# A change to a kernel

A Trainium2 kernel in raw Bass. Each change is traced through the code before it is run; then its result is given, and at the end why.

## The inputs

From the reference program:

~~~python
kernel_name = 'mk_conv_seq_d2_conv_nchw256_r4_32205c'
_drawn_inputs = setup_inputs
def setup_inputs(seed: int=0):
    np.random.seed(seed)
    _w = jnp.asarray
    def _rec_inputs():
        import jax
        import jax.numpy as jnp
        _gk = jax.random.key(seed)
        x = -0.000125 + 0.9999 * jax.random.normal(jax.random.fold_in(_gk, 1), (8, 64, 32, 32), jnp.float32)
        return x
    x = _rec_inputs()
    def _L0_conv_setup():
        import jax, jax.numpy as jnp
        import numpy as np
        HEADS = 8
        DIM_HEAD = 32
        EPS = 1e-05
        key = jax.random.key(seed)
        ks = jax.random.split(key, 4)
        dim = 64
        hidden = HEADS * DIM_HEAD
        x = jax.random.normal(ks[0], (8, dim, 32, 32), dtype=jnp.float32)
        g = jnp.ones((1, dim, 1, 1), jnp.float32)
        b = jnp.zeros((1, dim, 1, 1), jnp.float32)
        w_qkv = jax.random.normal(ks[1], (3 * hidden, dim), dtype=jnp.float32) * dim ** (-0.5)
        w_out = jax.random.normal(ks[2], (dim, hidden), dtype=jnp.float32) * hidden ** (-0.5)
        b_out = jnp.zeros((dim,), jnp.float32)
        return {'x': x, 'g': g, 'b': b, 'w_qkv': w_qkv, 'w_out': w_out, 'b_out': b_out}
    _L0_conv_all = _L0_conv_setup()
    _L0_conv_in = {k: v for k, v in _L0_conv_all.items() if k in ('g', 'b', 'w_qkv', 'w_out', 'b_out')}
    del _L0_conv_all
    def _L1_conv_setup():
        import jax, jax.numpy as jnp
        import numpy as np
        from jax import lax
        BN_EPS = 1e-05
        key = jax.random.key(seed)
        k1, k2 = jax.random.split(key)
        B, C, H, Wd = (32, 64, 56, 56)
        x = jax.random.normal(k1, (B, C, H, Wd), dtype=jnp.float32)
        W = jax.random.normal(k2, (C, C, 3, 3), dtype=jnp.float32) * 0.05
        gamma = jnp.ones((C,), dtype=jnp.float32)
        beta = jnp.zeros((C,), dtype=jnp.float32)
        return {'x': x, 'W': W, 'gamma': gamma, 'beta': beta}
    _L1_conv_all = _L1_conv_setup()
    _L1_conv_in = {k: v for k, v in _L1_conv_all.items() if k in ('W', 'gamma', 'beta')}
    del _L1_conv_all
    return {'x': x, 'L0_conv_g': _L0_conv_in['g'], 'L0_conv_b': _L0_conv_in['b'], 'L0_conv_w_qkv': _L0_conv_in['w_qkv'], 'L0_conv_w_out': _L0_conv_in['w_out'], 'L0_conv_b_out': _L0_conv_in['b_out'], 'L1_conv_W': _L1_conv_in['W'], 'L1_conv_gamma': _L1_conv_in['gamma'], 'L1_conv_beta': _L1_conv_in['beta']}
def setup_inputs(seed=0):
    import zlib
    import numpy as np
    out = dict(_drawn_inputs(seed))
    spreads = {'L0_conv_g': (1.0, 0.2),
     'L0_conv_b': (0.0, 0.1),
     'L0_conv_b_out': (0.0, 0.1),
     'L1_conv_gamma': (1.0, 0.2),
     'L1_conv_beta': (0.0, 0.1)}
    factors = {}
    for name, (base, spread) in spreads.items():
        noise = np.random.default_rng([zlib.crc32(name.encode()), seed]).standard_normal(out[name].shape)
        drawn = base * np.exp(spread * noise) if base else spread * noise
        out[name] = jnp.asarray(drawn.astype(out[name].dtype))
    for name, factor in factors.items():
        out[name] = (out[name] * factor).astype(out[name].dtype)
    return out
~~~

## The kernel

This version passes the check below. Parts that the changes do not touch are left out, as marked.

~~~python
import concourse.bass as bass
from concourse import mybir
from contextlib import ExitStack
def attention_then_binary_conv(nc, x, ln_g, ln_b, w_qkv, w_out, b_out, conv_w, bn_gamma, bn_beta, out):
    f32, bf16, f16 = mybir.dt.float32, mybir.dt.bfloat16, mybir.dt.float16
    ALU, ACT, AX = mybir.AluOpType, mybir.ActivationFunctionType, mybir.AxisListType
    B, C, H, W = x.shape
    P = 128
    N = H * W
    HID = w_out.shape[1]
    DH = 32
    HEADS = HID // DH
    NT = HID // P
    HPT = P // DH
    PAIRS = B // 2
    BANK = 512
    HALVES = N // BANK
    UNITS = PAIRS * HALVES
    CH = N // P
    CPB = CH // HALVES
    GROUPS = CH // 2
    TAPS = conv_w.shape[2] * conv_w.shape[3]
    ROWS = H // HALVES
    SCALE = float(DH) ** -0.5
    LN_EPS = BN_EPS = 1e-5
    LAST = B - 1
# ... lines 27 to 36 stand in the diff
    two = range(2)
    with ExitStack() as ctx:
        def sb(name, shape, dt=f32):
            return ctx.enter_context(nc.sbuf_tensor(name, shape, dt))
        def sem(name):
            return ctx.enter_context(nc.semaphore(name))
        ident = sb("ident", [P, P])
# ... lines 44 to 46 left out
        fold = sb("fold", [P, 2, C])
        fold_neg = sb("fold_neg", [P, 2, C])
        unfold = sb("unfold", [P, P])
# ... lines 50 to 52 left out
        head_mask = sb("head_mask", [P, HPT])
        t_mask = sb("t_mask", [C, 2, C])
        t_keys = sb("t_keys", [C, 2, C])
        t_all = sb("t_all", [C, 2, C])
        w_in = sb("w_in", [P, 3 * NT, C])
        wo_in = sb("wo_in", [C, HID])
        wc_in = sb("wc_in", [C, 2, C * TAPS])
        vec_rows = sb("vec_rows", [5, 2, C])
        vec = sb("vec", [P, 7])
        G_, B_, BO_, GA_, BE_, X1_, OUT_ = range(7)
        w_t = sb("w_t", [C, 3 * HID])
        wqv = sb("wqv", [P, 2 * NT, P])
        wk_hi = sb("wk_hi", [P, HID], bf16)
        wk_lo = sb("wk_lo", [P, HID], bf16)
        wk_max = sb("wk_max", [P, 2, HID], bf16)
        wo_heads = sb("wo_heads", [P, NT, HPT, C])
        u_all = sb("u_all", [P, HEADS, UZ])
        wc_flat = sb("wc_flat", [P, TAPS, C], bf16)
        wc_t = sb("wc_t", [P, 2, 6, C], bf16)
# ... lines 72 to 78 left out
        S = sb("S", [P, B, N], bf16)
        XT = sb("XT", [P, B, CH, 2, C], bf16)
        mx = sb("mx", [P, 2, NT], bf16)
        E = sb("E", [P, 2, CH, HID])
        e_lo = sb("e_lo", [P, 2, CH, HID], bf16)
        PT = sb("PT", [P, NT, P])
        rz = sb("rz", [P, NT])
        R = sb("R", [P, NT, 2, C])
        MM = sb("MM", [P, B, 2, C], bf16)
        SG = sb("SG", [P, B, H + 2, W + 2], bf16)
        Y = sb("Y", [P, N], f16)
        ST = sb("ST", [P, PAIRS, HALVES, 6])
        MV = sb("MV", [P, 2])
        bn = sb("bn", [P, 5])
        BN_SPREAD, BN_LN, BN_INV, BN_SCALE, BN_SHIFT = (slice(i, i + 1) for i in range(5))
        ps = ctx.enter_context(nc.psum_tensor("ps", [P, 8, BANK], f32))
# ... lines 95 to 107 stand in the diff
        m_ps = ps[:, 7, BANK // 2:BANK // 2 + P]
        f_ps = [banks(0), banks(2)]
        c_ps = [banks(4), banks(6), banks(0), banks(2)]
        fs_ps = ps[:, 4, 0:3]
        x_loaded = [sem(f"x_loaded{n}") for n in range(PAIRS + 1)]
        w_loaded, wo_loaded, wc_loaded = sem("w_loaded"), sem("wo_loaded"), sem("wc_loaded")
        vec_loaded, vec_ready = sem("vec_loaded"), sem("vec_ready")
        ident_zeroed, ident_ready, mats_ready = sem("ident_zeroed"), sem("ident_ready"), sem("mats_ready")
        dve_const, cst_ready, mask_ready = sem("dve_const"), sem("cst_ready"), sem("mask_ready")
        wct_zeroed, sg_zeroed = sem("wct_zeroed"), sem("sg_zeroed")
        wt_done, wt_ready, t_built = sem("wt_done"), sem("wt_ready"), sem("t_built")
        wvo_done, wo_ready, wv_ready = sem("wvo_done"), sem("wo_ready"), sem("wv_ready")
        wk_done, wkh_ready, wkl_ready, wkm_ready = sem("wk_done"), sem("wkh_ready"), sem("wkl_ready"), sem("wkm_ready")
        wqv_done, wqv_ready, u_done, u_ready, uz_ready = (
            sem("wqv_done"), sem("wqv_ready"), sem("u_done"), sem("u_ready"), sem("uz_ready"))
        ct_done, ct_kept, wct_ready = sem("ct_done"), sem("ct_kept"), sem("wct_ready")
        centered, squared, var_done, lnv_ready, rstd_ready = (
            sem("centered"), sem("squared"), sem("var_done"), sem("lnv_ready"), sem("rstd_ready"))
        scaled, hi_ready, lo_ready, xt_done = sem("scaled"), sem("hi_ready"), sem("lo_ready"), sem("xt_done")
        stacked = [sem(f"stacked{q}") for q in range(PAIRS)]
        xt_kept = [sem(f"xt_kept{s}") for s in two]
        xt_zeroed = sem("xt_zeroed")
        k_ready = [sem(f"k_ready{t}") for t in range(NT)]
        max_ready = [sem(f"max_ready{t}") for t in range(NT)]
        row_done, row_ready = sem("row_done"), sem("row_ready")
        kt_ready, exp_ready, elo_ready = sem("kt_ready"), sem("exp_ready"), sem("elo_ready")
# ... lines 134 to 146 left out
        def _(sp):
# ... lines 148 to 170 left out
            for n, (q, part) in enumerate(OUT_PARTS):
                by_pool = n in POOL_PARTS
                sp.wait_ge(o_pool if by_pool else o_dve, sum((m in POOL_PARTS) == by_pool for m in range(n + 1)))
                sp.dma_start(out_d[q, :, part], XN[:, q, part]).then_inc(stored, 16)
            sp.wait_ge(stored, 16 * len(OUT_PARTS))
        @block.gpsimd
        def _(pool):
            nc.gpsimd.memset(ident[:], 0.0).then_inc(ident_zeroed, 1)
            pool.wait_ge(ident_zeroed, 1)
            nc.gpsimd.affine_select(out=ident[:], in_=ident[:], compare_op=ALU.not_equal, fill=1.0, base=0,
# ... lines 181 to 184 left out
            nc.gpsimd.memset(wc_t[:], 0.0).then_inc(wct_zeroed, 1)
            pool.wait_ge(wkh_ready, 1)
            for s in two:
                nc.gpsimd.tensor_copy(wk_max[:, s, :], wk_hi[:]).then_inc(wkm_ready, 1)
            for q in range(PAIRS):
# ... lines 190 to 207 stand in the diff
                nc.gpsimd.tensor_tensor(XN[:, q, part], XN[:, q, part], X[:, q, part], ALU.add).then_inc(o_pool, 1)
        @block.scalar
        def _(act):
            act.dma_start(w_in[:], w_d).then_inc(w_loaded, 16)
            act.dma_start(wo_in[:], w_out).then_inc(wo_loaded, 16)
            act.dma_start(wc_in[:], conv_w.rearrange("o i h w -> o (i h w)").unsqueeze(1)
                          .broadcast_to([C, 2, C * TAPS])).then_inc(wc_loaded, 16)
            nc.scalar.preload_act_table_set("natural_log_exp_and_others")
            def square(n):
                act.wait_ge(centered, n + 1)
                if n >= 2:
                    act.wait_ge(var_done, n - 1)
                nc.scalar.activation(sq[:, n % 2, :], pc[n % PC], ACT.Square).then_inc(squared, 1)
            def inverse_std(n):
                act.wait_ge(var_done, n + 1)
                nc.scalar.activation(lnv[:, n % 2, :], pv[n % 2], ACT.Ln, bias=eps[:, 0:1]).then_inc(lnv_ready, 1)
                act.wait_ge(lnv_ready, n + 1)
                if n >= 2:
                    act.wait_ge(scaled, n - 1)
                nc.scalar.activation(rstd[:, n % 2, :], lnv[:, n % 2, :], ACT.Exp, scale=-0.5).then_inc(rstd_ready, 1)
            def keep_xt(n):
                q, h = n // HALVES, n % HALVES
                act.wait_ge(xt_done, n + 1)
                nc.scalar.copy(XT[:, 2 * q:2 * q + 2, h * CPB:(h + 1) * CPB].rearrange("p b k e c -> p (k e) b c"),
                               xt_ps[n % 2].rearrange("p (k b c) -> p k b c", b=2, c=C)).then_inc(xt_kept[n % 2], 1)
            def row(b):
                act.wait_ge(row_done, b + 1)
                act.wait_ge(wkm_ready, 2)
                nc.scalar.activation(wk_max[0:1, b % 2, :], row_ps, ACT.Copy, scale=-1.0 if b % 2 else 1.0
                                     ).then_inc(row_ready, 1)
# ... lines 238 to 271 stand in the diff
                    act.wait_ge(d_done, b - 1)
                nc.scalar.activation(E[:, b % 2, 2 * g:2 * g + 2, :].rearrange("p k j -> p (k j)"), kt_ps[g % 2],
                                     ACT.Exp).then_inc(exp_ready, 1)
            def keep_pt(b):
                act.wait_ge(d_done, b + 1)
                if b:
                    act.wait_ge(r_done, b)
                nc.scalar.copy(PT[:].rearrange("p t c -> p (t c)"), d_ps).then_inc(pt_ready, 1)
            def scale_r(b):
                act.wait_ge(rz_ready, b + 1)
                if b >= 2:
                    act.wait_ge(m_done, b // 2)
                for t in range(NT):
                    nc.scalar.activation(R[:, t, b % 2, :], r_ps[:, t, 0:C], ACT.Copy, scale=rz[:, t:t + 1]
                                         ).then_inc(r_ready, 1)
            for b in range(B):
# ... lines 288 to 300 stand in the diff
                half = slice(d * C, d * C + C)
                nc.scalar.activation(SG[half, 2 * q + d, 1:H + 1, 1:W + 1],
                                     X[half, q, :].rearrange("p (h w) -> p h w", h=H), ACT.Sign,
                                     bias=vec[half, X1_:X1_ + 1]).then_inc(sg_ready, 1)
            def keep_y(h):
                act.wait_ge(conv_done, h + 1)
                nc.scalar.copy(Y[:, h * BANK:(h + 1) * BANK], c_ps[0][:, h * BANK:(h + 1) * BANK]).then_inc(y_ready, 1)
            act.wait_ge(vec_ready, 2)
            keep_pt(LAST - 1)
            signs(0, 0)
            scale_r(LAST - 1)
            signs(0, 1)
            keep_pt(LAST)
            signs(1, 0)
            scale_r(LAST)
            signs(1, 1)
            for d in two:
# ... lines 318 to 320 left out
            for d in two:
# ... lines 322 to 327 left out
            nc.scalar.activation(bn[:, BN_INV], bn[:, BN_LN], ACT.Exp, scale=-0.5).then_inc(bn_act, 1)
            act.wait_ge(affine_ready, 1)
            for q, part in OUT_PARTS:
                src = Y[:, part] if q == 0 else c_ps[q][:, part]
                nc.scalar.activation(XN[:, q, part], src, ACT.Identity, bias=bn[:, BN_SHIFT], scale=bn[:, BN_SCALE]
                                     ).then_inc(t_ready, 1)
        @block.vector
        def _(dve):
            nc.vector.memset(mean_mat[:], 0.0).then_inc(mats_ready, 1)
            nc.vector.memset(eps[:], LN_EPS).then_inc(dve_const, 1)
            dve.wait_ge(mats_ready, 1)
            for d in two:
                nc.vector.memset(mean_mat[d * C:d * C + C, d * C:d * C + C], 1.0 / C).then_inc(mats_ready, 1)
            dve.wait_ge(ident_ready, 1)
# ... lines 342 to 355 stand in the diff
            dve.wait_ge(cst_ready, 2)
            for row in (0, C):
                nc.vector.memset(cst[row:row + 1, 0:1], 0.0).then_inc(cst_ready, 1)
                nc.vector.memset(cst[row:row + 1, 1:2], -1.0).then_inc(cst_ready, 1)
            nc.vector.memset(cst[C:C + 1, 2:3], 0.0).then_inc(cst_ready, 1)
# ... lines 361 to 363 left out
            for g in range(HPT):
                nc.vector.memset(head_mask[g * DH:(g + 1) * DH, g:g + 1], 1.0).then_inc(mask_ready, 1)
            for d in two:
                nc.vector.tensor_copy(t_mask[:, d, :], ident[0:C, 0:C]).then_inc(mask_ready, 1)
            dve.wait_ge(mask_ready, 1 + HPT + 2)
            nc.vector.memset(t_mask[0:1], -1.0).then_inc(mask_ready, 1)
            dve.wait_ge(mask_ready, 1 + HPT + 3)
            nc.vector.memset(t_mask[0:1, :, 0:1], 0.0).then_inc(mask_ready, 1)
            nc.vector.memset(u_all[:, :, C:UZ], 0.0).then_inc(uz_ready, 1)
# ... lines 373 to 382 stand in the diff
            nc.vector.tensor_scalar(t_all[:], t_mask[:], vec[0:C, G_:G_ + 1], None, ALU.mult).then_inc(t_built, 1)
# ... lines 384 to 398 stand in the diff
                dve.wait_ge(rstd_ready, n + 1)
                nc.vector.tensor_tensor(XN[:, q, part], pc[n % PC], rstd[:, n % 2, :], ALU.mult).then_inc(scaled, 1)
            def split_x(n):
                q, h = n // HALVES, n % HALVES
                part = slice(h * BANK, (h + 1) * BANK)
                dve.wait_ge(scaled, n + 1)
                if n == 0:
                    dve.wait_ge(cst_ready, 8)
                if n >= 4:
                    dve.wait_ge(xt_done, n - 3)
                    dve.wait_ge(stacked[q - 2], 64)
                nc.vector.tensor_scalar(x_hi[:, q % 2, part], XN[:, q, part], gate, const_hi, ALU.mult, ALU.add
                                        ).then_inc(hi_ready, 1)
                dve.wait_ge(hi_ready, n + 1)
                nc.vector.scalar_tensor_tensor(x_lo[:, q % 2, part], XN[:, q, part], gate,
                                               x_hi[:, q % 2, part], op0=ALU.mult, op1=ALU.subtract
                                               ).then_inc(lo_ready, 1)
            def keep_xt(n):
                q, h = n // HALVES, n % HALVES
                dve.wait_ge(xt_done, n + 1)
                nc.vector.tensor_copy(XT[:, 2 * q:2 * q + 2, h * CPB:(h + 1) * CPB]
                                      .rearrange("p b k e c -> p (k e) b c"),
                                      xt_ps[n % 2].rearrange("p (k b c) -> p k b c", b=2, c=C)
                                      ).then_inc(xt_kept[n % 2], 1)
            def row_max(b, t):
                dve.wait_ge(k_ready[t], b + 1)
# ... lines 425 to 445 stand in the diff
                    dve.wait_ge(d_done, b - 1)
                half = slice(h * CPB, (h + 1) * CPB)
                e = E[:, b % 2, half, :].rearrange("p k j -> p (k j)")
                nc.vector.tensor_tensor(e_lo[:, b % 2, half, :].rearrange("p k j -> p (k j)"), e,
                                        e.bitcast(bf16)[:, 1::2], ALU.subtract).then_inc(elo_ready, 1)
            def reciprocal_z(b):
                dve.wait_ge(r_done, b + 1)
                if b:
                    dve.wait_ge(r_ready, b * 2)
                nc.vector.reciprocal(rz[:].unsqueeze(2), r_ps[:, :, C:UZ]).then_inc(rz_ready, 1)
            def split_m(q):
                dve.wait_ge(m_done, q + 1)
                for d in two:
                    m = m_ps[:, d * C:(d + 1) * C]
                    nc.vector.tensor_scalar(MM[:, 2 * q + d, 0, :], m, mask_of[d], None, ALU.mult).then_inc(mm_hi, 1)
                    dve.wait_ge(mm_hi, 2 * q + d + 1)
                    nc.vector.scalar_tensor_tensor(MM[:, 2 * q + d, 1, :], m, mask_of[d], MM[:, 2 * q + d, 0, :],
                                                   op0=ALU.mult, op1=ALU.subtract).then_inc(mm_ready, 1)
            def add_input(q):
                dve.wait_ge(f_done[q % 2], q // 2 + 1)
                nc.vector.scalar_tensor_tensor(X[:, q, :], XN[:, q, :], vec[:, G_:G_ + 1], f_ps[q % 2],
                                               op0=ALU.mult, op1=ALU.add).then_inc(x1_ready, 1)
            def statistics(q, h):
                part = slice(h * BANK, (h + 1) * BANK)
                if q == 0:
                    dve.wait_ge(y_ready, h + 1)
                else:
                    dve.wait_ge(conv_done, HALVES * q + h + 1)
                nc.vector.bn_stats(ST[:, q, h, :], Y[:, part] if q == 0 else c_ps[q][:, part]).then_inc(st_ready, 1)
            for b in range(B):
# ... lines 476 to 490 stand in the diff
            add_input(1)
            add_input(2)
            reciprocal_z(LAST)
            split_m(3)
            add_input(3)
# ... lines 496 to 501 left out
            nc.vector.tensor_tensor(bn[:, BN_SCALE], bn[:, BN_INV], vec[:, GA_:GA_ + 1], ALU.mult
                                    ).then_inc(scale_ready, 1)
            dve.wait_ge(scale_ready, 1)
            nc.vector.scalar_tensor_tensor(bn[:, BN_SHIFT], fs_ps[:, 0:1], bn[:, BN_SCALE], vec[:, OUT_:OUT_ + 1],
                                           op0=ALU.mult, op1=ALU.add).then_inc(affine_ready, 1)
            for n, (q, part) in enumerate(OUT_PARTS):
                if n not in POOL_PARTS:
                    dve.wait_ge(t_ready, n + 1)
                    nc.vector.tensor_tensor(XN[:, q, part], XN[:, q, part], X[:, q, part], ALU.add
                                            ).then_inc(o_dve, 1)
        @block.tensor
        def _(pe):
            def center(n):
                q, h = n // HALVES, n % HALVES
                pe.wait_ge(x_loaded[n if q == 0 else q + 1], 16)
                if n >= PC:
                    pe.wait_ge(scaled, n - PC + 1)
                nc.tensor.matmul(pc[n % PC], center_mat[:], X[:, q, h * BANK:(h + 1) * BANK], start=True, stop=True
                                 ).then_inc(centered, 1)
            def variance(n):
                pe.wait_ge(squared, n + 1)
                if n >= 2:
                    pe.wait_ge(lnv_ready, n - 1)
                nc.tensor.matmul(pv[n % 2], mean_mat[:], sq[:, n % 2, :], start=True, stop=True
                                 ).then_inc(var_done, 1)
            def transpose_x(n):
                q, h = n // HALVES, n % HALVES
                pe.wait_ge(lo_ready, n + 1)
                if n >= 2:
                    pe.wait_ge(xt_kept[n % 2], n // 2)
                for k in range(CPB):
                    for e, src in enumerate((x_hi, x_lo)):
                        last = nc.tensor.transpose(xt_ps[n % 2][:, (2 * k + e) * P:(2 * k + e + 1) * P],
                                                   src[:, q % 2, (h * CPB + k) * P:(h * CPB + k + 1) * P],
                                                   ident_bf[:])
                last.then_inc(xt_done, 1)
# ... lines 538 to 544 stand in the diff
                last.then_inc(k_ready[t], 1)
# ... lines 546 to 551 stand in the diff
                last.then_inc(row_done, 1)
            def keys_t(b, g):
                if g == 0:
                    pe.wait_ge(row_ready, b + 1)
                if b * GROUPS + g >= 2:
                    pe.wait_ge(exp_ready, b * GROUPS + g - 1)
                for k in (2 * g, 2 * g + 1):
                    dst = kt_ps[g % 2][:, (k % 2) * HID:(k % 2 + 1) * HID]
                    chunk = S[:, b, k * P:(k + 1) * P]
                    nc.tensor.matmul(dst, chunk, wk_max[:, b % 2, :], start=True, stop=False)
                    last = nc.tensor.matmul(dst, chunk, wk_lo[:], start=False, stop=True)
                last.then_inc(kt_ready, 1)
            def context(b):
                if b:
                    pe.wait_ge(pt_ready, b)
                pe.wait_ge(exp_ready, (b + 1) * GROUPS)
# ... lines 568 to 572 left out
                for h in two:
                    pe.wait_ge(elo_ready, 2 * b + h + 1)
                    for k in range(h * CPB, (h + 1) * CPB):
                        d = k % 2
                        last = nc.tensor.matmul(d_ps[d * C:d * C + C, :], XT[:, b, k, 0, :], e_lo[:, b % 2, k, :],
                                                start=False, stop=(k >= CH - 2))
# ... lines 579 to 585 stand in the diff
                for h in range(HEADS):
                    t, g = h // HPT, h % HPT
                    last = nc.tensor.matmul(r_ps[g * DH:(g + 1) * DH, t, :], PT[:, t, g * DH:(g + 1) * DH],
                                            u_all[:, h, :], start=True, stop=True)
                last.then_inc(r_done, 1)
            def matrix(q):
                pe.wait_ge(r_ready, 4 * q + 4)
                for t in range(NT):
# ... lines 594 to 679 stand in the diff
                for h in range(HALVES):
                    for e in two:
                        for d in two:
                            last = nc.tensor.matmul(f_ps[q % 2][d * C:d * C + C, h * BANK:(h + 1) * BANK],
                                                    MM[:, 2 * q + d, e, :],
                                                    S[:, 2 * q + d, h * BANK:(h + 1) * BANK],
                                                    start=(e == 0), stop=(e == 1))
                last.then_inc(f_done[q % 2], 1)
            def convolve(q, h):
# ... lines 689 to 692 left out
                for k in range(6):
                    r, c = h * ROWS + k // 3, k % 3
                    for d in two:
                        last = nc.tensor.matmul(c_ps[q][d * C:d * C + C, h * BANK:(h + 1) * BANK],
                                                wc_t[:, d, k, :], SG[:, 2 * q + d, r:r + ROWS, c:c + W],
# ... lines 698 to 730 stand in the diff
            project(LAST)
            convolve(0, 0)
            matrix(3)
            convolve(0, 1)
            apply_matrix(3)
            pe.wait_ge(pt_ready, B)
            pe.wait_ge(mm_ready, B)
# ... lines 738 to 740 left out
            fold_mat, fold_neg_mat = fold[:].rearrange("p d c -> p (d c)"), fold_neg[:].rearrange("p d c -> p (d c)")
# ... lines 742 to 746 left out
            nc.tensor.matmul(fs_ps[:, 2:3], unfold[:], MV[:, 0:1], start=True, stop=True).then_inc(fold_done, 1)
# ... lines 748 to 765 left out
~~~

## The check

Each version is built for the chip and then run in the instruction-level simulator with its race detector on. The run must end, and the outputs must be finite and agree with the reference within bounds. A version can fail by a data race, a semaphore race, a deadlock, NaN or inf, wrong values, a read of memory that it has not written, or a refusal by the build. The simulator fills memory that was never written with NaN and refuses most reads of bytes that still belong to an earlier tile.

## Change 1, to the kernel above

~~~diff
--- before.py
+++ after.py
@@ -27,10 +27,10 @@
     UZ = C + 1
     OUT_PARTS = [(n // HALVES, slice(n % HALVES * BANK, (n % HALVES + 1) * BANK)) for n in range(PAIRS * HALVES)]
     POOL_PARTS = (3, 6)
-    XT_BY_ACT = (1, 3, 5)
-    PC = 3
+    XT_BY_ACT = (1, 3, 5, 6, 7)
+    PC = 4
     WARM = 7
-    TAPS_FIRST = 5
+    TAPS_FIRST = 8
     x_d = x.rearrange("(q b) c h w -> q (b c) (h w)", b=2)
     out_d = out.rearrange("(q b) c h w -> q (b c) (h w)", b=2)
     w_d = w_qkv.rearrange("(k p) i -> p k i", p=P)
@@ -95,13 +95,11 @@
         def banks(a, n=2):
             return ps[:, a:a + n, :].rearrange("p a n -> p (a n)")
         pc = [ps[:, n, :] for n in range(PC)]
-        prep = ps[:, 3, :]
         pv = [ps[:, 4, :], ps[:, 5, :]]
         xt_ps = [ps[:, 6, :].bitcast(bf16), ps[:, 7, :].bitcast(bf16)]
-        prep_b = ps[:, 6, :]
-        prep_c = ps[:, 7, :]
-        k_ps = [banks(2), banks(0)]
-        row_ps = ps[0:1, 2, 0:HID]
+        w_ps, o_ps = ps[:, 6, :], ps[:, 7, :]
+        k_ps = [banks(0), banks(2)]
+        row_ps = ps[0:1, 4, 0:HID]
         kt_ps = [ps[:, 4, :], ps[:, 5, :]]
         d_ps = ps[:, 6, 0:HID]
         r_ps = ps[:, 7, 0:NT * UZ].rearrange("p (t c) -> p t c", c=UZ)
@@ -190,18 +188,17 @@
                 for s in two:
                     pool.wait_ge(xt_kept[s], q + 1)
                 nc.gpsimd.memset(XT[:, 2 * q:2 * q + 2, :, 1, 0:1], 0.0).then_inc(xt_zeroed, 1)
-                if q == 2:
-                    pool.wait_ge(ct_kept, 2)
-                    pool.wait_ge(wct_zeroed, 1)
-                    copied = 0
-                    for d in two:
-                        own, ahead = slice(d * C, d * C + C), slice(C - d * C, P - d * C)
-                        for half, place, row in ((own, 0, 0), (ahead, 0, 1), (ahead, 3, 2)):
-                            if copied:
-                                pool.wait_ge(wct_ready, copied)
-                            nc.gpsimd.tensor_copy(wc_t[half, d, place:place + 3, :], wc_flat[half, 3 * row:3 * row + 3]
-                                                  ).then_inc(wct_ready, 1)
-                            copied += 1
+            pool.wait_ge(ct_kept, 2)
+            pool.wait_ge(wct_zeroed, 1)
+            copied = 0
+            for d in two:
+                own, ahead = slice(d * C, d * C + C), slice(C - d * C, P - d * C)
+                for half, place, row in ((own, 0, 0), (ahead, 0, 1), (ahead, 3, 2)):
+                    if copied:
+                        pool.wait_ge(wct_ready, copied)
+                    nc.gpsimd.tensor_copy(wc_t[half, d, place:place + 3, :], wc_flat[half, 3 * row:3 * row + 3]
+                                          ).then_inc(wct_ready, 1)
+                    copied += 1
             for n in POOL_PARTS:
                 q, part = OUT_PARTS[n]
                 pool.wait_ge(t_ready, n + 1)
@@ -238,34 +235,25 @@
             act.wait_ge(dve_const, 1)
             square(0)
             square(1)
-            inverse_std(0)
-            square(2)
-            act.wait_ge(wvo_done, 1)
-            nc.scalar.copy(w_t[:, 2 * HID:3 * HID], prep_b[0:C, 0:HID]).then_inc(wv_ready, 1)
-            inverse_std(1)
-            square(3)
-            for n in range(2, UNITS):
+            for n in range(UNITS):
                 inverse_std(n)
-                if n == 2:
-                    act.wait_ge(wqv_done, 1)
-                    nc.scalar.copy(wqv[:].rearrange("p t s -> p (t s)"), prep).then_inc(wqv_ready, 1)
-                if n == 4:
-                    act.wait_ge(u_done, 1)
-                    nc.scalar.activation(u_all[:, :, 0:C], prep.rearrange("p (h c) -> p h c", c=C), ACT.Copy,
-                                         scale=SCALE).then_inc(u_ready, 1)
-                if n == 5:
-                    act.wait_ge(ct_done, 1)
-                    nc.scalar.activation(wc_flat[:, 0:TAPS_FIRST].rearrange("p t c -> p (t c)"),
-                                         prep[:, 0:TAPS_FIRST * C], ACT.Sign).then_inc(ct_kept, 1)
-                if n == 6:
-                    act.wait_ge(ct_done, 2)
-                    nc.scalar.activation(wc_flat[:, TAPS_FIRST:TAPS].rearrange("p t c -> p (t c)"),
-                                         prep[:, 0:(TAPS - TAPS_FIRST) * C], ACT.Sign).then_inc(ct_kept, 1)
                 if n + 2 < UNITS:
                     square(n + 2)
+                if n == 1:
+                    act.wait_ge(wqv_done, 1)
+                    nc.scalar.copy(wqv[:].rearrange("p t s -> p (t s)"), w_ps).then_inc(wqv_ready, 1)
                 if n - 2 in XT_BY_ACT:
                     keep_xt(n - 2)
             row(0)
+            def out_weights():
+                act.wait_ge(u_done, 1)
+                act.wait_ge(uz_ready, 3)
+                nc.scalar.activation(u_all[:, :, 0:C], o_ps.rearrange("p (h c) -> p h c", c=C), ACT.Copy,
+                                     scale=SCALE).then_inc(u_ready, 1)
+            def tap_signs(part, first, end):
+                act.wait_ge(ct_done, part + 1)
+                nc.scalar.activation(wc_flat[:, first:end].rearrange("p t c -> p (t c)"),
+                                     o_ps[:, 0:(end - first) * C], ACT.Sign).then_inc(ct_kept, 1)
             def exp(b, g):
                 act.wait_ge(kt_ready, b * GROUPS + g + 1)
                 if b >= 2:
@@ -288,13 +276,23 @@
                 if b >= 2:
                     keep_pt(b - 2)
                 exp(b, 0)
+                if b == 0:
+                    keep_xt(UNITS - 2)
                 exp(b, 1)
+                if b == 0:
+                    keep_xt(UNITS - 1)
                 exp(b, 2)
+                if b == 0:
+                    out_weights()
                 if b >= 2:
                     scale_r(b - 2)
                 exp(b, 3)
+                if b == 1:
+                    tap_signs(0, 0, TAPS_FIRST)
                 if b + 1 < B:
                     row(b + 1)
+                if b == 1:
+                    tap_signs(1, TAPS_FIRST, TAPS)
             def signs(q, d):
                 act.wait_ge(sg_zeroed, 2)
                 act.wait_ge(x1_ready, q + 1)
@@ -342,14 +340,6 @@
             dve.wait_ge(mats_ready, 3)
             nc.vector.tensor_tensor(center_mat[:], ident[:], mean_mat[:], ALU.subtract).then_inc(mats_ready, 1)
             nc.vector.tensor_copy(ident_bf[:], ident[:]).then_inc(dve_const, 1)
-            nc.vector.tensor_tensor(unfold[:, 0:C], ident[:, 0:C], ident[:, C:P], ALU.add).then_inc(dve_const, 1)
-            dve.wait_ge(dve_const, 3)
-            for d in two:
-                nc.vector.tensor_scalar(fold[:, d, :], unfold[:, 0:C], 0.5, None, ALU.mult).then_inc(dve_const, 1)
-                nc.vector.tensor_scalar(fold_neg[:, d, :], unfold[:, 0:C], -0.5, None, ALU.mult).then_inc(dve_const, 1)
-            dve.wait_ge(dve_const, 7)
-            nc.vector.tensor_tensor(unfold[:], ident[:], fold[:].rearrange("p d c -> p (d c)"),
-                                    ALU.subtract).then_inc(dve_const, 1)
             nc.vector.memset(cst[:], 1.0).then_inc(cst_ready, 1)
             dve.wait_ge(cst_ready, 1)
             nc.vector.memset(const_hi, 0.0).then_inc(cst_ready, 1)
@@ -373,10 +363,18 @@
             dve.wait_ge(uz_ready, 1)
             for row in (0, C):
                 nc.vector.memset(u_all[row:row + 1, :, C:UZ], -1.0).then_inc(uz_ready, 1)
+            nc.vector.tensor_tensor(unfold[:, 0:C], ident[:, 0:C], ident[:, C:P], ALU.add).then_inc(dve_const, 1)
+            dve.wait_ge(dve_const, 3)
+            for d in two:
+                nc.vector.tensor_scalar(fold[:, d, :], unfold[:, 0:C], 0.5, None, ALU.mult).then_inc(dve_const, 1)
+                nc.vector.tensor_scalar(fold_neg[:, d, :], unfold[:, 0:C], -0.5, None, ALU.mult).then_inc(dve_const, 1)
+            dve.wait_ge(dve_const, 7)
+            nc.vector.tensor_tensor(unfold[:], ident[:], fold[:].rearrange("p d c -> p (d c)"),
+                                    ALU.subtract).then_inc(dve_const, 1)
             dve.wait_ge(wt_done, 1)
-            nc.vector.tensor_copy(w_t[:, 0:2 * HID], prep[0:C, :]).then_inc(wt_ready, 1)
+            nc.vector.tensor_copy(w_t[:, 0:2 * HID], w_ps[0:C, :]).then_inc(wt_ready, 1)
             dve.wait_ge(wvo_done, 1)
-            nc.vector.tensor_copy(vec[:, 0:5], prep_c[:, P:P + 5]).then_inc(vec_ready, 1)
+            nc.vector.tensor_copy(vec[:, 0:5], o_ps[:, HID + P:HID + P + 5]).then_inc(vec_ready, 1)
             dve.wait_ge(vec_ready, 1)
             dve.wait_ge(mask_ready, 1 + HPT + 4)
             nc.vector.tensor_scalar(t_keys[:], t_mask[:], vec[0:C, G_:G_ + 1], None, ALU.mult).then_inc(t_built, 1)
@@ -384,15 +382,17 @@
             dve.wait_ge(t_built, 2)
             nc.vector.tensor_scalar(t_all[:, :, 0:1], vec[0:C, B_:B_ + 1].unsqueeze(1).broadcast_to([C, 2, 1]),
                                     -1.0, None, ALU.mult).then_inc(t_built, 1)
-            nc.vector.tensor_tensor(wo_heads[:], prep_c[:, 0:P].rearrange("p (t c) -> p t c", c=C).unsqueeze(2)
+            nc.vector.tensor_copy(w_t[:, 2 * HID:3 * HID], o_ps[0:C, 0:HID]).then_inc(wv_ready, 1)
+            nc.vector.tensor_tensor(wo_heads[:], o_ps[:, HID:HID + P].rearrange("p (t c) -> p t c", c=C).unsqueeze(2)
                                     .broadcast_to([P, NT, HPT, C]),
                                     head_mask[:].unsqueeze(1).unsqueeze(3).broadcast_to([P, NT, HPT, C]),
                                     ALU.mult).then_inc(wo_ready, 1)
-            nc.vector.tensor_tensor(vec[:, X1_:X1_ + 1], vec[:, B_:B_ + 1], vec[:, BO_:BO_ + 1], ALU.add
-                                    ).then_inc(vec_ready, 1)
-            dve.wait_ge(vec_ready, 2)
-            nc.vector.tensor_tensor(vec[:, OUT_:OUT_ + 1], vec[:, X1_:X1_ + 1], vec[:, BE_:BE_ + 1], ALU.add
-                                    ).then_inc(vec_ready, 1)
+            def vector_sums():
+                nc.vector.tensor_tensor(vec[:, X1_:X1_ + 1], vec[:, B_:B_ + 1], vec[:, BO_:BO_ + 1], ALU.add
+                                        ).then_inc(vec_ready, 1)
+                dve.wait_ge(vec_ready, 2)
+                nc.vector.tensor_tensor(vec[:, OUT_:OUT_ + 1], vec[:, X1_:X1_ + 1], vec[:, BE_:BE_ + 1], ALU.add
+                                        ).then_inc(vec_ready, 1)
             def normalise(n):
                 q, h = n // HALVES, n % HALVES
                 part = slice(h * BANK, (h + 1) * BANK)
@@ -425,21 +425,22 @@
                 if b >= 2:
                     dve.wait_ge(row_done, b - 1)
                 nc.vector.tensor_reduce(mx[:, b % 2, t:t + 1], k_ps[t], AX.X, ALU.max).then_inc(max_ready[t], 1)
-            for n in range(UNITS):
+            for n in range(UNITS - 2):
                 normalise(n)
                 split_x(n)
                 if n == 1:
                     dve.wait_ge(wk_done, 1)
-                    nc.vector.tensor_copy(wk_hi[:], prep_c[:, 0:HID]).then_inc(wkh_ready, 1)
+                    nc.vector.tensor_copy(wk_hi[:], o_ps[:, 0:HID]).then_inc(wkh_ready, 1)
                     dve.wait_ge(wkh_ready, 1)
-                    nc.vector.tensor_tensor(wk_lo[:], prep_c[:, 0:HID], wk_hi[:], ALU.subtract).then_inc(wkl_ready, 1)
+                    nc.vector.tensor_tensor(wk_lo[:], o_ps[:, 0:HID], wk_hi[:], ALU.subtract).then_inc(wkl_ready, 1)
                 if n >= 2 and n - 2 not in XT_BY_ACT:
                     keep_xt(n - 2)
-                if n == UNITS - 2:
-                    row_max(0, 0)
+            normalise(UNITS - 2)
+            keep_xt(UNITS - 4)
+            row_max(0, 0)
+            normalise(UNITS - 1)
             row_max(0, 1)
-            for n in (UNITS - 2, UNITS - 1):
-                keep_xt(n)
+            split_x(UNITS - 2)
             def split_lo(b, h):
                 dve.wait_ge(exp_ready, b * GROUPS + 2 * h + 2)
                 if b >= 2:
@@ -476,15 +477,19 @@
                 if b + 1 < B:
                     row_max(b + 1, 0)
                     row_max(b + 1, 1)
+                if b >= 2:
+                    reciprocal_z(b - 2)
                 if b >= 4 and b % 2 == 0:
                     split_m(b // 2 - 2)
+                if b == 0:
+                    split_x(UNITS - 1)
+                if b == 1:
+                    vector_sums()
                 if b:
                     split_lo(b - 1, 1)
+                if b == LAST:
+                    add_input(0)
                 split_lo(b, 0)
-                if b >= 2:
-                    reciprocal_z(b - 2)
-            dve.wait_ge(vec_ready, 3)
-            add_input(0)
             split_lo(LAST, 1)
             split_m(2)
             reciprocal_z(LAST - 1)
@@ -538,7 +543,8 @@
             def keys(b, t):
                 if b:
                     pe.wait_ge(max_ready[t], b)
-                    pe.wait_ge(row_ready, b)
+                if b % 2 == 0:
+                    pe.wait_ge(stacked[b // 2], 64)
                 for h in two:
                     last = nc.tensor.matmul(k_ps[t][:, h * BANK:(h + 1) * BANK], wk_hi[:, t * P:(t + 1) * P],
                                             S[:, b, h * BANK:(h + 1) * BANK], start=True, stop=True)
@@ -546,6 +552,8 @@
             def max_row(b):
                 for t in range(NT):
                     pe.wait_ge(max_ready[t], b + 1)
+                if b:
+                    pe.wait_ge(exp_ready, b * GROUPS - 1)
                 for t in range(NT):
                     last = nc.tensor.matmul(row_ps[:, t * P:(t + 1) * P], mx[:, b % 2, t:t + 1], ident_bf[:],
                                             start=True, stop=True)
@@ -579,7 +587,9 @@
                 last.then_inc(d_done, 1)
             def project(b):
                 pe.wait_ge(pt_ready, b + 1)
-                if b:
+                if b == 0:
+                    pe.wait_ge(ct_kept, 2)
+                else:
                     pe.wait_ge(r_ready, b * 2)
                 if b >= 2:
                     pe.wait_ge(mm_ready, b // 2 * 2)
@@ -594,86 +604,74 @@
                     last = nc.tensor.matmul(m_ps, wqv[:, t, :], R[:, t].rearrange("p b c -> p (b c)"), start=(t == 0),
                                             stop=(t == NT - 1))
                 last.then_inc(m_done, 1)
+            def make_keys_weights():
+                pe.wait_ge(t_built, 3)
+                pe.wait_ge(wt_ready, 1)
+                pe.wait_ge(wv_ready, 1)
+                pe.wait_ge(wo_ready, 1)
+                nc.tensor.matmul(o_ps[:, 0:HID], t_keys[:].rearrange("c d s -> c (d s)"), w_t[:, 0:HID],
+                                 start=True, stop=True).then_inc(wk_done, 1)
+            def make_query_value_weights():
+                for j in range(2 * NT):
+                    last = nc.tensor.matmul(w_ps[:, j * P:(j + 1) * P], w_t[:, HID + j * P:HID + (j + 1) * P],
+                                            t_all[:].rearrange("c d s -> c (d s)"), start=True, stop=True)
+                last.then_inc(wqv_done, 1)
+            def make_out_weights():
+                pe.wait_ge(xt_kept[1], UNITS // 2)
+                for t in range(NT):
+                    last = nc.tensor.matmul(o_ps[:, t * HPT * C:(t + 1) * HPT * C], wqv[:, NT + t, :],
+                                            wo_heads[:, t].rearrange("p h c -> p (h c)"), start=True, stop=True)
+                last.then_inc(u_done, 1)
+            def transpose_taps(first, end):
+                taps = wc_in[:].rearrange("o d (i t) -> o t (d i)", t=TAPS)
+                for k in range(first, end):
+                    last = nc.tensor.transpose(o_ps[:, (k - first) * C:(k - first + 1) * C], taps[:, k, :],
+                                               ident[0:C, 0:C])
+                last.then_inc(ct_done, 1)
             pe.wait_ge(mats_ready, 3)
             for _ in range(WARM):
                 nc.tensor.matmul(ps[:, 7, 0:P], mean_mat[:], mean_mat[:], start=True, stop=True)
             pe.wait_ge(mats_ready, 4)
             center(0)
-            center(1)
             pe.wait_ge(w_loaded, 16)
             for j in range(2 * NT):
-                last = nc.tensor.transpose(prep[0:C, j * P:(j + 1) * P], w_in[:, (NT + j) % (2 * NT), :], ident[:])
+                last = nc.tensor.transpose(w_ps[0:C, j * P:(j + 1) * P], w_in[:, (NT + j) % (2 * NT), :], ident[:])
             last.then_inc(wt_done, 1)
+            center(1)
+            variance(0)
             for t in range(NT):
-                nc.tensor.transpose(prep_b[0:C, t * P:(t + 1) * P], w_in[:, 2 * NT + t, :], ident[:])
+                nc.tensor.transpose(o_ps[0:C, t * P:(t + 1) * P], w_in[:, 2 * NT + t, :], ident[:])
             pe.wait_ge(wo_loaded, 16)
             for t in range(NT):
-                nc.tensor.transpose(prep_c[:, t * C:(t + 1) * C], wo_in[:, t * P:(t + 1) * P], ident[0:C, 0:C])
-            variance(0)
+                nc.tensor.transpose(o_ps[:, HID + t * C:HID + (t + 1) * C], wo_in[:, t * P:(t + 1) * P],
+                                    ident[0:C, 0:C])
             pe.wait_ge(vec_loaded, 5 * 16)
-            nc.tensor.transpose(prep_c[:, P:P + 5], vec_rows[:].rearrange("v d c -> v (d c)"), ident[0:5, 0:5]
-                                ).then_inc(wvo_done, 1)
+            nc.tensor.transpose(o_ps[:, HID + P:HID + P + 5], vec_rows[:].rearrange("v d c -> v (d c)"),
+                                ident[0:5, 0:5]).then_inc(wvo_done, 1)
             variance(1)
             center(2)
-            def make_keys_weights():
-                pe.wait_ge(t_built, 3)
-                pe.wait_ge(wt_ready, 1)
-                pe.wait_ge(vec_ready, 1)
-                pe.wait_ge(wo_ready, 1)
-                nc.tensor.matmul(prep_c[:, 0:HID], t_keys[:].rearrange("c d s -> c (d s)"), w_t[:, 0:HID],
-                                 start=True, stop=True).then_inc(wk_done, 1)
-            def make_query_value_weights():
-                pe.wait_ge(wv_ready, 1)
-                for j in range(2 * NT):
-                    last = nc.tensor.matmul(prep[:, j * P:(j + 1) * P], w_t[:, HID + j * P:HID + (j + 1) * P],
-                                            t_all[:].rearrange("c d s -> c (d s)"), start=True, stop=True)
-                last.then_inc(wqv_done, 1)
-            def make_out_weights():
-                pe.wait_ge(wqv_ready, 1)
-                for t in range(NT):
-                    last = nc.tensor.matmul(prep[:, t * HPT * C:(t + 1) * HPT * C], wqv[:, NT + t, :],
-                                            wo_heads[:, t].rearrange("p h c -> p (h c)"), start=True, stop=True)
-                last.then_inc(u_done, 1)
-            def transpose_taps(first, end):
-                pe.wait_ge(wc_loaded, 16)
-                taps = wc_in[:].rearrange("o d (i t) -> o t (d i)", t=TAPS)
-                for k in range(first, end):
-                    last = nc.tensor.transpose(prep[:, (k - first) * C:(k - first + 1) * C], taps[:, k, :],
-                                               ident[0:C, 0:C])
-                last.then_inc(ct_done, 1)
             center(3)
             make_keys_weights()
             make_query_value_weights()
             for n in range(2, UNITS):
                 variance(n)
-                if n == 3:
-                    make_out_weights()
-                if n == 4:
-                    pe.wait_ge(u_ready, 1)
-                    transpose_taps(0, TAPS_FIRST)
-                if n == 5:
-                    pe.wait_ge(ct_kept, 1)
-                    transpose_taps(TAPS_FIRST, TAPS)
+                if n + 2 < UNITS:
+                    center(n + 2)
+                if n == 2:
+                    pe.wait_ge(wqv_ready, 1)
                 if n == 3:
                     pe.wait_ge(wkl_ready, 1)
+                if n == UNITS - 1:
+                    pe.wait_ge(scaled, UNITS - 2)
+                    keys(0, 0)
                 transpose_x(n - 2)
-                if n + 2 < UNITS:
-                    center(n + 2)
-                if n == UNITS - 2:
-                    pe.wait_ge(ct_kept, 2)
-                    pe.wait_ge(scaled, UNITS - 2)
-                    pe.wait_ge(wkh_ready, 1)
-                    pe.wait_ge(stacked[0], 64)
-                    keys(0, 0)
             pe.wait_ge(scaled, UNITS)
             keys(0, 1)
+            pe.wait_ge(lnv_ready, UNITS)
             max_row(0)
-            for n in (UNITS - 2, UNITS - 1):
-                transpose_x(n)
-            pe.wait_ge(lnv_ready, UNITS)
-            pe.wait_ge(wkl_ready, 1)
-            pe.wait_ge(uz_ready, 3)
-            pe.wait_ge(u_ready, 1)
+            keys(1, 0)
+            keys(1, 1)
+            transpose_x(UNITS - 2)
             def apply_matrix(q):
                 pe.wait_ge(mm_ready, 2 * q + 2)
                 pe.wait_ge(x1_ready, max(q - 1, 0))
@@ -698,33 +696,38 @@
                                                 start=(k == 0), stop=(k == 5))
                 last.then_inc(conv_done, 1)
             for b in range(B):
-                if b + 1 < B:
-                    if (b + 1) % 2 == 0:
-                        pe.wait_ge(stacked[(b + 1) // 2], 64)
-                    keys(b + 1, 0)
-                    keys(b + 1, 1)
                 keys_t(b, 0)
                 if b >= 4 and b % 2 == 0:
                     matrix(b // 2 - 2)
                 keys_t(b, 1)
-                if b == 2:
-                    pe.wait_ge(xt_kept[1], UNITS // 2)
                 if b >= 2:
                     project(b - 2)
                 keys_t(b, 2)
+                if b == 0:
+                    transpose_x(UNITS - 1)
                 keys_t(b, 3)
+                if b == 0:
+                    make_out_weights()
+                if b == 1:
+                    pe.wait_ge(u_ready, 1)
+                    pe.wait_ge(wc_loaded, 16)
+                    transpose_taps(0, TAPS_FIRST)
                 if b + 1 < B:
                     max_row(b + 1)
+                if b + 2 < B:
+                    keys(b + 2, 0)
+                    keys(b + 2, 1)
+                if b >= LAST - 1:
+                    apply_matrix(b - LAST + 1)
                 if b == 1:
                     pe.wait_ge(xt_kept[0], UNITS // 2)
-                if b == LAST:
-                    pe.wait_ge(row_ready, B)
-                    apply_matrix(0)
                 if b:
                     context(b - 1)
+                if b == 1:
+                    pe.wait_ge(ct_kept, 1)
+                    transpose_taps(TAPS_FIRST, TAPS)
             pe.wait_ge(wct_ready, 6)
             matrix(2)
-            apply_matrix(1)
             project(LAST - 1)
             context(LAST)
             apply_matrix(2)
~~~

### Trace

1. Hunks, in order.
 - Constants: `XT_BY_ACT` gains 6 and 7, `PC` goes 3 to 4, `TAPS_FIRST` goes 5 to 8.
 - PSUM map: `prep`, `prep_b`, `prep_c` become `w_ps` (bank 6) and `o_ps` (bank 7); `k_ps` is banks 0-1 and 2-3; `row_ps` moves to bank 4.
 - Pool: the tap copies leave the `q` loop.
 - ACT: the preparation loop is shortened; `out_weights`, `tap_signs`, `keep_xt(6)` and `keep_xt(7)` move into the batch loop.
 - DVE: the fold matrices come later, `w_t` value columns are copied here, `vector_sums` is deferred, the last `split_x` calls are moved, and `reciprocal_z(b - 2)` goes ahead of `split_m`.
 - PE: keys run two batches ahead, `max_row` waits on `exp_ready`, `project(0)` waits on `ct_kept`, and preparation uses banks 6 and 7.
 Sizes: N=1024, CH=8, GROUPS=4, UNITS=8, B=8, NT=2, HID=256, C=64.

2. Do the wider rings fit? `pc` takes banks 0-3, `pv` 4-5, `xt_ps` 6-7. `transpose_taps(0, 8)` writes 8·64 = 512 fp32 columns, exactly one bank. `o_ps` at preparation holds 0:256, 256:384 and 384:389, all inside bank 7.

3. Is `w_ps` free when `transpose_x(0)` writes bank 6? PE at n=2 waits `wqv_ready` 1, which ACT increments at its n=1 after `wqv_done`. The earlier DVE read into `w_t` is covered by `wt_ready` 1 in `make_keys_weights`. Bank 7 for `transpose_x(1)` is covered by `wkl_ready` 1. `make_keys_weights` overwrites `o_ps[:, 0:HID]` after `wv_ready` and `wo_ready`. The `vec` copy is finished too, since DVE waits `vec_ready` 1 before issuing those. These accesses are ordered.

4. Who keeps each XT unit? DVE: 0, 2 (loop n=2, 4) and 4 (explicit). ACT: 1, 3, 5 (loop n=3, 5, 7), then 6 and 7 in batch 0. `xt_kept[0]` is raised by DVE three times and then by ACT. The ACT increment follows `xt_done` 7, and `transpose_x(6)` waits `xt_kept[0]` 3, so no wait can be met by a different increment.

5. Preparation order. PE n=7 waits `scaled` 6 and then writes banks 0-1 in `keys(0, 0)`; centers 0, 1, 4, 5 have been consumed. `keys(0, 1)` waits `scaled` 8. `max_row(0)` writes bank 4 after `lnv_ready` 8. DVE does `row_max(0, 0)` before `normalise(7)`; PE issues `keys(0, 0)` before waiting for `scaled` 8, so no cycle is formed. `split_x(6)` follows `row_max(0, 1)`, and PE reaches `transpose_x(6)` after it.

6. Batch 0. ACT runs `exp(0, 0)`, `keep_xt(6)`, `exp(0, 1)`, `keep_xt(7)`. PE runs `transpose_x(7)` after `keys_t(0, 2)`, which needs `exp_ready` 1, and it needs `lo_ready` 8 from the DVE `split_x(7)` placed after `row_max(1, 1)`. `make_out_weights` waits `xt_kept[1]` 4, so bank 7 has been read. ACT `out_weights` needs `u_done`, which PE gives after `keys_t(0, 3)`, itself needing `exp_ready` 2. This runs through.

7. Does `max_row(1)` overwrite live keys in bank 4? The last use of `kt_ps[0]` in batch 0 is g=2, whose exp brings `exp_ready` to 3. The wait is `b * GROUPS - 1` = 3. For the next write, `keys_t(1, 0)` waits `row_ready` 2. The bank is handed over both ways.

8. Batch 1. `transpose_taps(0, 8)` waits `u_ready` 1, the second part waits `ct_kept` 1, and ACT takes `ct_done` 1, then `row(2)`, then `ct_done` 2. PE's `context(0)` lies between; it needs `elo_ready` 2, which DVE produces once `exp_ready` is 4. `project(0)` waits `ct_kept` 2 before writing `r_ps` in bank 7. Lines 568-572 are left out and are not guessed at.

9. Batches 2 and 3. DVE b=2: `row_max(3, ·)`, then `reciprocal_z(0)` waiting `r_done` 1. PE b=2 runs `project(0)` after `keys_t(2, 1)`, with `pt_ready` 1 from ACT's `keep_pt(0)`; its `if b >= 2` wait does not apply. At b=3 `project(1)` waits `pt_ready` 2 and `r_ready` 2 only, and `reciprocal_z(1)` gets `r_done` 2.

10. Batch 4, with the reordered DVE body: does `reciprocal_z(2)` depend on something behind it on DVE? DVE order at b=4 is `row_max(5, 0)`, `row_max(5, 1)`, `reciprocal_z(2)`, `split_m(0)`. The first wait inside `reciprocal_z(2)` is `dve.wait_ge(r_done, b + 1)`, that is `r_done` 3. Each `project` call adds one, so the third comes only from `project(2)`, which PE calls at b=4.

11. `project(2)` executes `if b >= 2: pe.wait_ge(mm_ready, b // 2 * 2)`, that is `mm_ready` 2. `mm_ready` is incremented in `split_m`, once per `d`; two increments mean `split_m(0)` has run. The loop condition `b >= 4 and b % 2 == 0` first calls `split_m(b // 2 - 2)` = `split_m(0)` at b=4, after the blocked `reciprocal_z(2)`.

12. Could `split_m(0)` run ahead, or PE pass the wait? The DVE queue is strict FIFO and the wait sits on that engine's stream. PE reaches `matrix(0)` after `keys_t(4, 0)`: it needs `r_ready` 4, met by ACT's `scale_r(1)` at b=3, so `m_done` rises to 1. PE then does `keys_t(4, 1)` and stops in `project(2)` at `mm_ready` 0 < 2. DVE stops at `r_done` 2 < 3. ACT passes `keep_pt(2)` and later stops at `scale_r(2)` for `rz_ready` 3. In the old order `split_m` preceded `split_lo` and `reciprocal_z` stood at the end of the body, so the cycle is new.

13. Remaining places, briefly. `add_input(0)` at b=7 uses `f_done[0]` from `apply_matrix(0)` at PE b=6; it is never reached. The moved fold code counts `dve_const` 1, 2, 3, then 7, matching its waits. `vector_sums` runs at DVE b=1 after `vec_ready` 1.

14. Weighing. The accesses traced before batch 4 are each closed by a wait, and no earlier race was found. The cycle `reciprocal_z(2)` → `project(2)` → `split_m(0)` → behind `reciprocal_z(2)` depends on no timing and holds on every schedule. The forecast is a deadlock in batch 4.

Verdict before the run: it deadlocks (chance of passing: 2 in 100).

### Result

The version deadlocked.

~~~text
DeadlockException: Deadlock detected!
simulate(): machine quiescent with 42 timeline(s) still parked — deadlock:
  core 0 I-1182: parked on SemWait { wait: SyncWait { sync_type: semaphore, id: 167, ant_name: Some("mm_ready"), wait_mode: sem_ge_imm, wait_value: Some(2), wait_reg: None }, receive_overhead_ns: 29 }
  core 0 I-159: parked on SemWait { wait: SyncWait { sync_type: semaphore, id: 185, ant_name: Some("t_ready"), wait_mode: sem_ge_imm, wait_value: Some(4), wait_reg: None }, receive_overhead_ns: 35 }
[cut]
~~~

## Trying a fix

Steps 10 to 12 found this fault: I-1182, parked on `mm_ready` 2, fits `project(2)`, while the third `r_done` is owed to `reciprocal_z(2)` ahead of `split_m(0)`. I-159's `t_ready` 4 fits Pool's output wait. The rest of the 42 is cut.

~~~diff
--- before.py
+++ after.py
@@ -478,8 +478,8 @@
                     row_max(b + 1, 0)
                     row_max(b + 1, 1)
-                if b >= 2:
-                    reciprocal_z(b - 2)
                 if b >= 4 and b % 2 == 0:
                     split_m(b // 2 - 2)
+                if b >= 2:
+                    reciprocal_z(b - 2)
                 if b == 0:
                     split_x(UNITS - 1)
~~~

At b=4 `split_m(0)` needs only `m_done` 1 from the earlier `matrix(0)`, and then raises `mm_ready` to 2, so `project(2)` can feed `reciprocal_z(2)`. The pair at b=6 follows the same order. No count changes. The remaining risk is a fault hidden behind batch 4: the dropped wait for `vec_ready` 3, the early `apply_matrix` calls, or left-out tail lines. The printed waits there appear closed, so passing is likely. Chance of passing: 85 in 100.

The patched version passed the check.

The run confirms that the swap removes the deadlock and the check found no fault behind batch 4, the dropped wait for `vec_ready` 3 included; the patched version was not run on a chip. It cures the fault without an added wait. It gives up only the place of `reciprocal_z` ahead of `split_m` at b=4 and b=6; the call still precedes `split_lo`. No other printed place needs mending.

## Why change 1 failed

The rule comes from the code: each engine's stream stops at its own wait, so a call must not stand ahead of one that its producer on another engine needs. The Trainium skill's "PSUM — Partial Sum Buffer" calls the VectorE queue strict FIFO, so a chip would hang too (not run). Before the change `reciprocal_z` stood at the end of the body, behind `split_m`, and that order protected these waits.

The trace in hindsight. The forecast was right and its cause is the real one; steps 10 to 12 decided it.

Step 12 is false where it says ACT "later stops at `scale_r(2)` for `rz_ready` 3". At b=4 ACT issues `exp(4, 2)` before `scale_r(2)`. That exp waits for `kt_ready` 4·4+2+1 = 19, while the tensor queue, halted in `project(2)` after `keys_t(4, 1)`, has given 18. ACT therefore stops at `exp(4, 2)`; the cycle is unaffected.

Step 8 left the unseen part of `context` open. No second fault was named, and the patched version, which differs from the failing one only in this order, supports the earlier steps' finding of no race.

To carry over. When calls are reordered within one engine's loop body, take every trip on which both are active, beginning with the first, and check whether the call now in front waits for another engine's step that itself needs the call now behind. Here one producer, `split_m`, begins only at b=4, so the earlier trips show nothing.
